# A change to a kernel

A Trainium2 kernel in Tile. Each change is traced through the code before it is run; then its result is given, and at the end why.

## The inputs

The reference program's inputs, by name, type and shape:

~~~text
x: float32 [4, 512, 512]
ctx_1024: float32 [4, 512, 256]
mask_BxS2_bf1: bool [4, 512]
L0_attn_Wq_w: float32 [512, 512]
L0_attn_Wq_b: float32 [512]
L0_attn_Wk_w: float32 [32, 512]
L0_attn_Wk_b: float32 [32]
L0_attn_Wv_w: float32 [32, 512]
L0_attn_Wv_b: float32 [32]
L0_xattn_Wq: float32 [128, 256]
L0_xattn_bq: float32 [128]
L0_xattn_Wk: float32 [128, 256]
L0_xattn_bk: float32 [128]
L0_ffn_gate_up_packed: int32 [2816, 64]
L0_ffn_gate_up_scales: float16 [4, 2816]
L0_ffn_down_packed: int32 [512, 176]
L0_ffn_down_scales: float16 [11, 512]
L1_attn_Wqkv_w: float32 [1536, 512]
L1_attn_Wqkv_b: float32 [1536]
L1_attn_out_w: float32 [512, 512]
L1_attn_out_b: float32 [512]
L1_xattn_Wq: float32 [512, 2048]
L1_xattn_Wk: float32 [256, 1024]
L1_xattn_Wv: float32 [256, 1024]
L1_xattn_Wo: float32 [2048, 512]
L1_ffn_Wr: float32 [32, 512]
L1_ffn_U: float32 [32, 512, 16]
L1_ffn_V: float32 [32, 16, 512]
L1_ffn_attr: float32 [32, 32]
L1_ffn_Wa: float32 [1, 32]
~~~

## The kernel

This version passes the check below. Parts that the changes do not touch are left out, as marked.

~~~python
import heapq
import math
from contextlib import ExitStack, nullcontext
import concourse.bass as bass
import concourse.tile as tile
from concourse import mybir
from concourse.masks import make_identity
from concourse._compat import with_exitstack
F32 = mybir.dt.float32
F32R = mybir.dt.float32r
F16 = mybir.dt.float16
BF16 = mybir.dt.bfloat16
U16 = mybir.dt.uint16
# ... lines 14 to 17 left out
AX = mybir.AxisListType
P = 128
NB = 4
S = 512
D = 512
QT = S // P
KC = D // P
NH = 16
HD = 32
HG = P // HD
CD = 256
CC = CD // P
FI = 1408
NI = FI // P
XH = 128
NS = 32
R = 16
LN_EPS = 1e-5
RMS_EPS = 1e-6
BIG = 1e30
# ... lines 38 to 44 stand in the diff
ADD0, ADD1 = 1, 0
BANKS = {"mm": 5, "sc": 2, "acc": 1}
Y = "acc", "mm", "mm", "mm"
TAGS = {"pj": "mm", "st": "mm"}
LN0, LN1 = 1.5, 1.5
SUMS = 6.5
# ... lines 51 to 62 stand in the diff
        self.tile, self.ops = tile, ops
    def _op(name):
        return lambda self, *a, **k: View(self.tile, self.ops + ((name, a, k),))
    __getitem__, rearrange, bitcast = _op("__getitem__"), _op("rearrange"), _op("bitcast")
    unsqueeze, to_broadcast = _op("unsqueeze"), _op("to_broadcast")
    def real(self):
        got = self.tile.real()
        for name, a, k in self.ops:
            got = getattr(got, name)(*a, **k)
        return got
    def dtype(self):
        got = self.tile.dtype
        for name, a, _ in self.ops:
            got = a[0] if name == "bitcast" else got
        return got
    def box(self):
        got = [(0, n) for n in self.tile.shape]
        for name, a, _ in self.ops:
            if name == "bitcast":
                continue
            if name == "__getitem__":
                for d, i in enumerate(a[0] if isinstance(a[0], tuple) else a):
                    if isinstance(i, slice):
                        lo, hi, _ = i.indices(self.tile.shape[d])
                    else:
                        lo, hi = i, i + 1
                    got[d] = lo, hi
            break
        return tuple(got)
class Tile_:
    def __init__(self, shape, dtype, make, key, cap):
        self.shape, self.dtype, self.make, self.key, self.cap = shape, dtype, make, key, cap
        self.got, self.seen, self.slot = None, [], None
    def real(self):
        if self.got is None:
            self.got = self.make(self.slot)
        return self.got
class Pool_:
    def __init__(self, pool, bufs, n):
        self.pool, self.bufs, self.n = pool, bufs, n
    def tile(self, shape, dtype, **k):
        tag = k.get("tag") or k["name"]
        def make(slot):
            where = {} if slot is None else {"tag": f"{tag}.{slot}", "bufs": 1}
            return self.pool.tile(list(shape), dtype, name=k["name"], **where)
# ... lines 108 to 114 stand in the diff
        self.tasks = []
        for e in ("tensor", "vector", "scalar", "gpsimd", "sync"):
            setattr(self, e, RecordedEngine(self, e))
    def add(self, engine, name, a, k):
        outs = [v for v in (a[0], k.get("accum_out")) if isinstance(v, View)]
        if name == "tensor_tensor_reduce":
# ... lines 121 to 129 stand in the diff
            self.tasks.append(t)
        t.calls.append((name, a, k))
# ... lines 132 to 143 stand in the diff
                keep.append((box, t, w))
                v.tile.seen = keep
class RecordedEngine:
    def __init__(self, rec, engine):
        self.rec, self.engine = rec, engine
    def __getattr__(self, name):
        return lambda *a, **k: self.rec.add(self.engine, name, a, k)
def width(v):
    n = 1
    for lo, hi in v.box()[1:]:
        n *= hi - lo
    return n
def cost(engine, name, outs, ins, k, nth):
    n = width((outs or ins)[0])
    narrow = any(v.dtype() in (U8, U16, F16, BF16) for v in (outs or ins)[:1])
    if engine == "sync" or name == "dma_start":
        lo, hi = (outs or ins)[0].box()[0]
        return 0.65, n * (hi - lo) * (2 if narrow else 4) / 360e3
    if engine == "tensor":
        f = ins[-1].dtype() == F32
# ... lines 164 to 174 stand in the diff
            return 0.04 + n * 0.00083, 0
        return 0.95 if n < 64 else 0.17 + n * 0.00206, 0
    if engine == "scalar":
        accum = k.get("accum_out") is not None
        return 0.05 + n * 0.00083 + 0.093 * max(extra, accum) + 0.135 * accum, 0
    if name == "reciprocal":
# ... lines 181 to 185 left out
    sb = all(v.tile.key[0] != "ps" for v in ins)
# ... lines 187 to 198 left out
def arrange(tasks):
    for t in tasks:
        t.left, t.next, t.start = len(t.preds), [], None
    for t in tasks:
        for p in t.preds:
# ... lines 204 to 210 stand in the diff
                    tile.key, {"n": 0, "lo": 0, "got": set(), "free": [(0.0, i) for i in range(tile.cap)], "wait": []}
                )
                tile.at, tile.tag, tile.live = tag["n"], tag, False
# ... lines 214 to 220 left out
    events, due = [], set()
    def wake(t, e):
        ev = max(t, free[e]), e
        if ev not in due:
            due.add(ev)
            heapq.heappush(events, ev)
    def arm(t):
        est = 0.0
        for p in t.preds:
            est = max(est, p.end + LATENCY[p.engine].get(t.engine, 0.0))
        heapq.heappush(future[t.engine], (est, t.n, t))
        wake(est, t.engine)
    def room(t, now):
        for tile in t.tiles:
            if tile.cap and not tile.live:
                tag = tile.tag
                n = tile.at - tag["lo"] - sum(1 for g in tag["got"] if g < tile.at)
                if len(tag["free"]) <= n:
                    tag["wait"].append(t.engine)
                    return None
                at = sorted(tag["free"])[n if STRICT else 0][0]
# ... lines 242 to 245 left out
    def take(t, now):
# ... lines 247 to 251 left out
                tag["got"].add(tile.at)
# ... lines 253 to 261 left out
        if t.engine == "sync":
            dma["free"] = max(dma["free"], t.end + 0.65) + t.delay
            t.end = dma["free"] + 0.9
            dma["ends"].append(t.end)
            if len(dma["ends"]) >= 8:
                free["sync"] = max(free["sync"], dma["ends"][-8])
        for tile in t.tiles:
            if tile.cap:
                tile.users -= 1
                tile.end = max(tile.end, t.end)
                if not tile.users:
                    heapq.heappush(tile.tag["free"], (tile.end + SLOT, tile.slot))
                    for e in tile.tag["wait"]:
                        wake(tile.end + SLOT, e)
# ... lines 276 to 278 left out
            if not u.left:
                arm(u)
        wake(free[t.engine], t.engine)
# ... lines 282 to 288 stand in the diff
        if now < free[e]:
            continue
        while future[e] and future[e][0][0] <= now:
# ... lines 292 to 299 stand in the diff
            back.append((n, t))
        for b in back:
            heapq.heappush(ready[e], b)
        if got:
            take(got, now)
            done.append(got)
        elif future[e]:
            wake(future[e][0][0], e)
    assert len(done) == len(tasks), (len(done), len(tasks))
    return done
@with_exitstack
def decoder_kernel(ctx: ExitStack, tc: tile.TileContext, a: dict, out: bass.AP):
# ... lines 312 to 314 left out
    def pool(name, bufs, n=None, **k):
        return Pool_(ctx.enter_context(tc.tile_pool(name=name, bufs=bufs or 1, **k)), bufs, n or name)
    base = pool("base", None)
    small = pool("small", 4)
    wp = pool("weights", WBUFS)
    tp_ = pool("tiles", TBUFS)
# ... lines 321 to 329 stand in the diff
    nc.scalar.dma_start(mask8, a["mask_col"])
    scales16 = base.tile([P, 2 * NI * KC], F16, name="scales16")
    nc.scalar.dma_start(scales16, a["gu_cols"])
    scales = base.tile([P, 2 * NI * KC], F32, name="scales")
    ident = base.tile([P, P], F32, name="ident")
    make_identity(real, ident.real())
    identr = base.tile([P, P], F32R, name="identr")
    nc.vector.tensor_copy(identr, ident)
    ones = base.tile([P, HD], F32, name="ones")
# ... lines 339 to 346 left out
    nc.gpsimd.iota(desc_i, pattern=[[-1, NS]], base=NS, channel_multiplier=0)
    desc = base.tile([P, NS], F32, name="desc")
    nc.vector.tensor_copy(desc, desc_i)
# ... lines 350 to 355 stand in the diff
        for j, fn in enumerate(fns):
            clock["n"] += 1
            heapq.heappush(plan, (t0 + (t1 - t0) * (j + 0.5) / len(fns), clock["n"], fn))
    def after(dt, fn):
        put(clock["now"] + dt, clock["now"] + dt, [fn])
    def urgent(n):
        return tc.high_priority(n) if n else nullcontext()
    def f32(t):
        return t.bitcast(F32)
    def T(dt=F32, shape=(P, S), name="t"):
        return tp_.tile(list(shape), dt, tag="t", name=name)
    def pair(shape=(P, S), name="p"):
        return T(F32R, shape, name + "h"), T(F32R, shape, name + "l")
    def psum(tag):
        tag = TAGS.get(tag, tag)
        return ps.tile([P, S], F32, tag=tag, name=tag, bufs=BANKS[tag])
    def mm(dst, pairs, start=True, stop=True):
        for i, (l, r) in enumerate(pairs):
            nc.tensor.matmul(
                dst, lhsT=l, rhs=r, start=start and i == 0, stop=stop and i == len(pairs) - 1
            )
    def three(dst, pairs, start=True, stop=True):
        got = []
        for (lh, ll), (rh, rl) in pairs:
            got += [(lh, rh), (lh, rl), (ll, rh)]
        mm(dst, got, start, stop)
    def at(pr, *ix):
        return pr[0][ix], pr[1][ix]
    def split(pr, src, bias=None, dt=0.3):
        hi, lo = pr
        def high():
          with urgent(UH):
            if bias is None:
                nc.scalar.copy(hi, src)
            else:
                nc.scalar.activation(hi, src, AF.Identity, bias=bias)
        def low():
          with urgent(UL):
            if bias is None:
                nc.vector.tensor_tensor(lo, src, f32(hi), ALU.subtract)
            else:
                nc.vector.scalar_tensor_tensor(lo, src, bias, f32(hi), ALU.add, ALU.subtract)
        after(dt, high)
        after(dt + 0.7, low)
    def split_sbuf(pr, src, dt, act=False):
        hi, lo = pr
        after(dt, lambda: nc.scalar.copy(hi, src) if act else nc.vector.tensor_copy(hi, src))
        after(dt + 0.8, lambda: nc.gpsimd.tensor_tensor(lo, src, f32(hi), ALU.subtract))
    def inv_sqrt(dst, src):
        nc.gpsimd.tensor_tensor(dst, src, mhalf, ALU.pow)
    def add_to_x(t, src):
        nc.vector.tensor_tensor(x[:, t, :], x[:, t, :], src, ALU.add)
    tok = lambda t: slice(t * P, (t + 1) * P)
    ALL = slice(None)
    stored, early = {}, []
    def split_weight(key, src, cols, keep=True, act=False):
        w = wp.tile([P, 2, S], F32R, tag="w", name="w")
        st = T(name="ws")
        nc.sync.dma_start(st if cols is None else st.rearrange("p (c o) -> p c o", c=cols), src)
        split_sbuf((w[:, 0, :], w[:, 1, :]), st, 3.5, act)
        if keep:
            stored[key] = dram.tile([P, 2, S], F32R, name=f"scr_{len(stored)}")
            after(8, lambda: nc.sync.dma_start(f32(stored[key]), f32(w)))
        return w
    def weight(t, key, src, cols=None, keep=False):
        got = {}
        def load():
# ... lines 423 to 435 stand in the diff
        return parts
    def chunks(w):
        return w.rearrange("(c p) o -> p c o", p=P)
    def layernorm_T(t0, t1, b, before=None):
        st = {"hT": [None] * KC, "h": [None] * QT}
        def stats(t):
            if t == 0:
                st["mv"] = small.tile([P, QT, 2], F32, name="mv")
            s6 = small.tile([P, 6], F32, name="s6")
            nc.vector.bn_stats(s6, x[:, b * QT + t, :])
            nc.vector.bn_aggr(st["mv"][:, t, :], s6)
        def rstd():
            var = small.tile([P, QT], F32, name="var")
            nc.vector.tensor_scalar(var, st["mv"][:, :, 1], LN_EPS, None, ALU.add)
            st["rstd"] = small.tile([P, QT], F32, name="rstd")
            inv_sqrt(st["rstd"], var)
        def norm(t):
            h = st["h"][t] = T(name="h")
            nc.vector.tensor_scalar(
                h,
                x[:, b * QT + t, :],
                st["mv"][:, t, 0:1],
                st["rstd"][:, t : t + 1],
                ALU.subtract,
                ALU.mult,
            )
        def turn(c):
            tp = psum("pj")
            for t in range(QT):
                nc.tensor.transpose(tp[:, tok(t)], st["h"][t][:, c * P : (c + 1) * P], ident)
            st["hT"][c] = pair(name="hT")
            split(st["hT"][c], tp)
        m, n = t0 + (t1 - t0) * 0.45, t0 + (t1 - t0) * 0.7
        put(t0, m, [lambda t=t: stats(t) for t in range(QT)])
        put(m, m, [rstd])
        put(m + 0.1, n, [lambda t=t: norm(t) for t in range(QT)])
        put(n, t1, [lambda c=c: turn(c) for c in range(KC)])
        return st["hT"]
    def context(t, b):
        cT = []
        def load(c):
            st = T(name="cst")
            nc.sync.dma_start(st, a["ctxT"][c * P : (c + 1) * P, b * S : (b + 1) * S])
            pr = pair(name="cT")
            split_sbuf(pr, st, 3.5)
            cT.append(pr)
        put(t, t + 1, [lambda c=c: load(c) for c in range(CC)])
        return cT
    def project(t0, t1, w, hT, n, done, tag="pj"):
        pieces(t0, t1, n, lambda k: (w(k), at(hT[k])), done, tag)
    def pieces(t0, t1, n, operands, done, tag="pj", wide=False):
        got = {}
# ... lines 488 to 498 left out
        got = [T(F32R, name="stack") for _ in range(HG)]
# ... lines 500 to 504 left out
        for part in range(2):
# ... lines 506 to 511 left out
    def group(t0, per, u, keys, values, done, on_dve, lead):
        def score(h, t):
            if h == 0 and t == 0:
                u["nm"] = small.tile([P, QT, HG], F32, name="nm")
            sc = psum("sc")
            nc.tensor.matmul(
                sc, lhsT=u["qs"][h][0:M0, tok(t)], rhs=keys(h)[0:M0, :], start=True, stop=True
# ... lines 519 to 521 left out
                    nc.vector.tensor_reduce(u["nm"][:, t, h : h + 1], sc, AX.X, ALU.max, negate=True)
            after(0.3, most)
        def maxima():
            nm = u["nm"]
# ... lines 526 to 528 left out
            def turn():
                tag = TAGS.get("pj", "pj")
                tp = ps.tile([P, S], F32R, tag=tag, name="pjm", bufs=BANKS[tag])
                for t in range(QT):
                    nc.tensor.transpose(
                        tp[0 : 2 * HG, tok(t)],
                        nms[:, t, :, :].rearrange("p h j -> p (h j)"),
                        identr,
                    )
                mT = T(F32R, name="mT")
                after(0.3, lambda: nc.scalar.copy(mT[0 : 2 * HG, :], f32(tp)[0 : 2 * HG, :]))
                for h in range(HG):
                    after(
                        0.9,
                        lambda h=h: nc.sync.dma_start(
                            f32(u["qs"][h])[M0 : M0 + 2, :], f32(mT)[2 * h : 2 * h + 2, :]
                        ),
                    )
            after(1.2, turn)
        u["pT"], u["acc"] = {}, [None] * HG
        def exps(k, h):
# ... lines 550 to 562 left out
            def add():
                if k == 1:
                    u["acc"][h] = T(name="acc")
                first = u["pT"][0, h] if k == 1 else u["acc"][h]
                eng = nc.vector if k == QT - 1 and h < on_dve else nc.gpsimd
                eng.tensor_tensor(u["acc"][h], first, pT, ALU.add)
# ... lines 569 to 584 left out
        def sums():
            pd = psum("pj")
            rows = [u["acc"]] + [[u["pT"][QT - 1, h] for h in range(HG)]] * (on_dve < 0)
            for n, row in enumerate(rows):
                for h in range(HG):
                    nc.tensor.matmul(
                        pd[h * HD : (h + 1) * HD, :],
# ... lines 592 to 596 left out
            done(u["oT"], pd)
        put(
            t0 - lead[0] * per,
            t0 - lead[1] * per,
            [lambda h=h, t=t: score(h, t) for h in range(HG) for t in range(QT)],
        )
        put(t0 - lead[1] * per + 1, t0 - lead[1] * per + 1, [maxima])
        put(t0, t0 + per, [lambda k=k, h=h: exps(k, h) for k in range(QT) for h in range(HG)])
        for k in range(QT):
            e = t0 + per * (4 * k + 5.5) / 16
# ... lines 607 to 612 stand in the diff
    wkv = weight(-25, "kv0", chunks(a["wkv0"]), KC)
    for b in range(NB):
        tb = now + 4 * b * per - (A0 + 0.25) * per
        hT = layernorm_T(tb - (0.25 + LN0) * per, tb - 0.25 * per, b)
        kv = {}
        def turn_values(kv=kv):
            pv = psum("pj")[:, 0 : QT * HD].rearrange("p (k e) -> p k e", k=QT)
            for k in range(QT):
                nc.tensor.transpose(pv[:, k, :], kv["vT"][M0:P, tok(k)], ident[M0:P, M0:P])
            kv["v"] = small.tile([P, QT, HD], F32, name="v", bufs=2)
            nc.vector.tensor_copy(kv["v"], pv)
        def keys_values(pk, kv=kv, turn_values=turn_values):
            ks = kv["ks"] = T(F32R, name="ks")
            nc.gpsimd.memset(f32(ks)[M0:P, :], 1.0)
            nc.scalar.activation(ks[0:M0, :], pk[0:M0, :], AF.Identity, bias=cols[0:M0, 4:5])
            r = slice(HD, 2 * HD)
            after(
# ... lines 630 to 635 left out
            nc.scalar.activation(
                kv["vT"][M0:P, :], pk[M0:P, :], AF.Identity, bias=cols[M0:P, 4:5]
            )
            after(2.5, turn_values)
        project(tb - 0.25 * per, tb, lambda k: wkv(slice(k * P, (k + 1) * P)), hT, KC, keys_values)
        for c in range(KC):
            t0 = now + (4 * b + c) * per
            u = {}
            def queries(pq, u=u, c=c):
                q = pair(name="q")
                split(q, pq, cols[:, c : c + 1], 2.5)
                u["qs"] = stacks(q, (0, 0, 1), 3.6)
            project(
                t0 - A0 * per - W0,
                t0 - A0 * per + W0,
                lambda k, c=c: wq0[k](slice(c * P, (c + 1) * P)),
                hT,
                KC,
                queries,
# ... lines 655 to 668 stand in the diff
                        nc.tensor.transpose(pon[:, tok(t)], oT[:, tok(t)], ident)
                    on = T(name="on")
                    def over():
                        nc.vector.tensor_tensor(
                            on.rearrange("p (g e) -> p g e", e=HD),
                            pon.rearrange("p (g e) -> p g e", e=HD),
                            rd.rearrange("p t h -> p (t h)")
                            .unsqueeze(2)
                            .to_broadcast([P, QT * HG, HD]),
                            ALU.mult,
                        )
                    def add():
                        xc = x[:, b * QT : (b + 1) * QT, c * P : (c + 1) * P]
                        nc.gpsimd.tensor_tensor(
                            xc, xc, on.rearrange("p (t e) -> p t e", t=QT), ALU.add
# ... lines 684 to 718 stand in the diff
            lambda: dve.tensor_scalar(
                w, w, shift, 0xF000, ALU.logical_shift_left, ALU.bitwise_and
            ),
            lambda: dve.tensor_scalar(f, w, 6, 0x3E00, ALU.logical_shift_right, ALU.bitwise_or),
            lambda: dve.tensor_scalar(g, fb, 0.25, -0.25, ALU.min, ALU.add),
# ... lines 724 to 790 stand in the diff
            if t % 2:
                nc.vector.tensor_copy(ys[t], y[t])
            else:
                nc.scalar.copy(ys[t], y[t])
        ss = small.tile([P, QT], F32, name="ss")
        rr = small.tile([P, QT], F32, name="rr")
        def square(t):
            sq = T(name="sq")
            nc.scalar.activation(sq, ys[t], AF.Square, accum_out=ss[:, t : t + 1])
        def root():
            ms = small.tile([P, QT], F32, name="ms")
            nc.vector.tensor_scalar(ms, ss, 1.0 / D, RMS_EPS / 256, ALU.mult, ALU.add)
            inv_sqrt(rr, ms)
        def add(t):
            xt = x[:, b * QT + t, :]
            nc.vector.scalar_tensor_tensor(xt, ys[t], rr[:, t : t + 1], xt, ALU.mult, ALU.add)
        for t in range(QT):
            after(1 + t, lambda t=t: square(t))
            after(8 + t, lambda t=t: add(t))
# ... lines 810 to 816 stand in the diff
        y = {}
        for i in range(NI):
            t0 = tb + i * per
            st = {}
            def silu(pg, st=st):
                st["g"] = T(name="sg")
                nc.scalar.activation(st["g"], pg, AF.Silu, scale=4.0)
            def times(pu, st=st):
                hm = T(name="hm")
                nc.vector.tensor_tensor(hm, st["g"], pu, ALU.mult)
# ... lines 827 to 883 stand in the diff
    def load_bias():
        bias_row["t"] = T(name="outb")
        nc.sync.dma_start(bias_row["t"], a["outb"].to_broadcast([P, D]))
    put(now - 3.2 * per, now - 3.2 * per, [load_bias])
    for b in range(NB):
        tb = now + 4 * b * per - (A1 + 0.2) * per
        hT = layernorm_T(tb - LN1 * per, tb, b)
        def add_bias(t, b=b):
            xt = x[:, b * QT + t, :]
            nc.gpsimd.tensor_tensor(xt, xt, bias_row["t"], ALU.add)
        put(tb + 0.1 * per, tb + 2 * per, [lambda t=t, f=add_bias: f(t) for t in range(QT)])
        wv = [
            weight(
                tb + (0.9 + 0.1 * c) * per,
                ("v1", c),
                a["wqkv1"][c * P : (c + 1) * P, 2 * D : 3 * D],
                keep=True,
            )
            for c in range(KC)
# ... lines 903 to 917 left out
        for c in range(KC):
            t0 = now + (4 * b + c) * per
            u = {}
            for j in range(2):
                n0 = j * D + c * P
                w = weight(
# ... lines 924 to 927 left out
                    keep=True,
# ... lines 929 to 947 left out
            def normalise(w, pd, c=c, oT=oT):
                rd = T(name="rdT")
# ... lines 950 to 974 left out
        for t in range(QT):
            to = te + 0.7 * per * (t + 0.5) / QT
            pieces(
# ... lines 978 to 981 left out
                lambda po, t=t, b=b: add_to_x(b * QT + t, po),
            )
    now += 16 * per
    per = PER_X1
    now += GAP_X1
    for b in range(NB):
        tb = now + NH * b * per
        cT = context(tb - 3.2 * per, b)
        hT = layernorm_T(tb - 1.9 * per, tb - 1.1 * per, b)
# ... lines 991 to 997 left out
        for g in range(4):
            tg = tb + 4 * g * per
            kv = {"k": [None] * 2, "v": [None] * 2}
            wk = weight(
# ... lines 1002 to 1005 left out
                keep=True,
            )
            wv = weight(
# ... lines 1009 to 1012 left out
                keep=True,
# ... lines 1014 to 1043 left out
            for i in range(4):
                h = 4 * g + i
                t0 = tg + i * per
                wq = weight(
# ... lines 1048 to 1051 left out
                    keep=True,
# ... lines 1053 to 1065 left out
                def score(t, u=u, kv=kv, i=i, mk=mk):
                    sc = psum("sc")
                    three(sc, [(at(u["q"], ALL, tok(t)), at(kv["k"][i // 2]))])
                    pe = u["pe"][t] = T(name="pe")
                    nm = small.tile([P, 1], F32, name="nmc", bufs=6)
# ... lines 1071 to 1075 left out
                    den = small.tile([P, 1], F32, name="denc", bufs=6)
# ... lines 1077 to 1080 left out
                def scale(t, u=u):
                    rec = small.tile([P, 1], F32, name="recc", bufs=6)
# ... lines 1083 to 1085 left out
                def turn(k, u=u):
                    tp = psum("st")
                    for t in range(QT):
                        nc.tensor.transpose(
                            tp[:, tok(t)], u["pe"][t][:, k * P : (k + 1) * P], ident
                        )
                    u["pT"][k] = pair(name="pT")
                    split(u["pT"][k], tp)
# ... lines 1094 to 1114 left out
            wo = [
                weight(
# ... lines 1117 to 1119 left out
                    keep=True,
# ... lines 1121 to 1123 left out
            def project_out(t, b=b, oT=oT, wo=wo):
                po = psum("pj")
# ... lines 1126 to 1129 left out
    per = PER_R1
    now += GAP_R1
    r1 = {}
    def prepare():
# ... lines 1134 to 1145 left out
        wr = r1["wr"] = tuple(
            small.tile([P, KC, NS], F32R, name=f"wr{j}", bufs=1) for j in range(2)
# ... lines 1148 to 1160 left out
    def slots(name):
        return small.tile([P, QT, NS], F32, name=name, bufs=2)
# ... lines 1163 to 1173 left out
    for b in range(NB):
        t0 = now + b * per
        hT = layernorm_T(t0 - 2.1 * per, t0 - 1.5 * per, b)
# ... lines 1177 to 1187 left out
        def gates(u=u):
# ... lines 1189 to 1191 left out
            sc = slots("scn")
# ... lines 1193 to 1195 left out
            o1 = first_max(sc, m1, "o1")
# ... lines 1197 to 1215 left out
        def inner(t, u=u, hT=hT):
            pu = psum(("acc", "st")[t % 2])
            three(pu, [(at(hT[c], ALL, tok(t)), wu[c]()) for c in range(KC)])
            gu = u["gu"][t] = T(name="gu")
# ... lines 1220 to 1225 left out
        def turn(c, u=u):
            tp = psum("st")
            for t in range(QT):
                nc.tensor.transpose(tp[:, tok(t)], u["gu"][t][:, c * P : (c + 1) * P], ident)
            u["gT"][c] = pair(name="gT")
            split(u["gT"][c], tp)
        def outer(t, u=u, b=b):
            po = psum("pj")
# ... lines 1234 to 1243 left out
    for key, src, c in early:
# ... lines 1245 to 1255 left out
    done = arrange(nc.tasks)
# ... lines 1257 to 1266 left out
def _layout(i):
# ... lines 1268 to 1276 left out
    got = {
        "x": i["x"],
        "ctxT": i["ctx_1024"].reshape(NB * S, CD).T,
        "mask_row": mask,
        "mask_col": mask.reshape(NB * QT, P).T,
        "cols": np.concatenate(
# ... lines 1283 to 1290 left out
        ),
        "outb": i["L1_attn_out_b"][None],
        "wq0": i["L0_attn_Wq_w"].T,
# ... lines 1294 to 1300 stand in the diff
        "wqkv1": i["L1_attn_Wqkv_w"].T,
        "wout1": i["L1_attn_out_w"].T,
        "xwq1": i["L1_xattn_Wq"],
# ... lines 1304 to 1307 left out
        "wu1": i["L1_ffn_U"].transpose(1, 0, 2).reshape(D, NS * R),
        "wrv1": i["L1_ffn_V"].reshape(NS * R, D),
# ... lines 1310 to 1326 left out
~~~

## The check

Each version is built for the chip and then run in the instruction-level simulator with its race detector on. The run must end, and the outputs must be finite and agree with the reference within bounds. A version can fail by a data race, a semaphore race, a deadlock, NaN or inf, wrong values, a read of memory that it has not written, or a refusal by the build. The simulator fills memory that was never written with NaN and refuses most reads of bytes that still belong to an earlier tile. Tile gives a tile its slot at its first write; tiles of one tag take their slots in the order in which the code first writes them, while other ready work may be reordered; a deadlock over slots is found when the kernel is built.

## Change 1, to the kernel above

~~~diff
--- before.py
+++ after.py
@@ -38,7 +38,8 @@
 TBUFS = 57
 WBUFS = 11
 START = 45.0
-PER_L0, PER_X0, PER_FF, PER_F1, PER_L1, PER_X1, PER_R1 = 16.5, 19.5, 7.8, 6.1, 22.5, 13.5, 25.0
+DQ = 100.0
+PER_L0, PER_X0, PER_F1, PER_L1, PER_X1, PER_R1 = 16.5, 12.5, 6.1, 22.5, 13.5, 25.0
 GAP_FF, GAP_L1, GAP_X1, GAP_R1 = 2.0, 14.0, 20.0, 50.0
 A0, A1 = 2.8, 2.2
 BL0, BL1 = (2.0, 1.0), (1.5, 0.6)
@@ -51,12 +52,17 @@
 OUT1 = 2.4
 UM, UE, UH, UL = 0, 0, 0, 0
 STRICT = False
+WARM = 0
+LOOK = {"tensor": 99999, "vector": 99999, "scalar": 99999, "gpsimd": 99999, "sync": 99999}
+T_X0, PER_A0 = 10.0, 60.0
+EARLY = "v1", "qk1", "o1"
+ACT_JIT = True
+EVAC = "AA01"
 PIN = "tensor", "vector", "scalar", "gpsimd", "sync"
 DEBUG = None
 W0, W1, WV, WO = 5.0, 0, 0, 0
-ACT_EARLY = True
+ACT_EARLY = False
 LEAD_FF = 8.0
-LEAD_DQ = 18.0
 M0 = 96
 class View:
     def __init__(self, tile, ops=()):
@@ -108,7 +114,7 @@
         return View(Tile_(shape, dtype, make, (self.n, tag), k.get("bufs", self.bufs)))
 class Task:
     def __init__(self, n, engine):
-        self.n, self.engine, self.calls, self.preds, self.tiles = n, engine, [], set(), set()
+        self.n, self.engine, self.calls, self.preds, self.tiles = n, engine, [], {}, {}
         self.time = self.delay = 0.0
 class Recorder:
     def __init__(self):
@@ -121,9 +127,10 @@
             outs.append(a[-1])
         ins = [v for v in a[1:] + tuple(k.values()) if isinstance(v, View)]
         ins = [v for v in ins if not any(v is o for o in outs)]
-        q0 = outs[0].box()[0][0] if name == "matmul" else 0
+        q0, q1 = outs[0].box()[0] if outs else (0, 0)
         last = self.tasks[-1] if self.tasks else None
-        if q0 and last.engine == "tensor":
+        beside = name == "matmul" and q1 - q0 == HD and last and last.engine == "tensor"
+        if beside and outs[0].tile in last.tiles:
             t = last
         else:
             t = Task(len(self.tasks), engine)
@@ -132,12 +139,12 @@
         t.time, t.delay = cost(engine, name, outs, ins, k, len(t.calls))
         for views, w in ((ins, False), (outs, True)):
             for v in views:
-                t.tiles.add(v.tile)
+                t.tiles[v.tile] = True
                 box, keep = v.box(), []
                 for b, u, uw in v.tile.seen:
                     meet = all(p < r and q < s for (p, s), (q, r) in zip(b, box))
                     if meet and (w or uw) and u is not t:
-                        t.preds.add(u)
+                        t.preds[u] = True
                     inside = all(q <= p and s <= r for (p, s), (q, r) in zip(b, box))
                     if not (w and inside):
                         keep.append((b, u, uw))
@@ -164,11 +171,11 @@
         if name == "transpose":
             return n * (2 if f else 1) / 2400 + 0.002, 0
         if nth > 1 or f:
-            return 0.854 + 0.025 * nth, 0
+            n = n / 2400 * (4 if f else 1)
+            return n + 0.025 * nth + (nth - 1) // 4 * n, 0
         return n / 2400 * (1 if n >= 256 else 4) + 0.002, 0
     if ins:
         n = min(n, width(ins[0])) if name == "reciprocal" else max(n, width(ins[0]))
-    n = min(n, 512)
     extra = sum(width(v) == 1 for v in ins[1:]) + (k.get('accum_out') is not None) * 0
     if engine == "gpsimd":
         if name == "memset":
@@ -204,7 +211,7 @@
             p.next.append(t)
     tags = {}
     for t in tasks:
-        for tile in sorted(t.tiles, key=id):
+        for tile in t.tiles:
             if tile.cap and not hasattr(tile, "users"):
                 tile.users, tile.end = 0, 0.0
                 tag = tags.setdefault(
@@ -282,7 +289,7 @@
     for t in tasks:
         if not t.left:
             arm(t)
-    done = []
+    done, low = [], 0
     while events:
         now, e = heapq.heappop(events)
         due.remove((now, e))
@@ -292,8 +299,14 @@
             _, n, t = heapq.heappop(future[e])
             heapq.heappush(ready[e], (n, t))
         back, got = [], None
+        while low < len(tasks) and tasks[low].start is not None:
+            low += 1
         while ready[e]:
             n, t = heapq.heappop(ready[e])
+            if n > low + LOOK[e]:
+                back.append((n, t))
+                wake(now + 0.3, e)
+                break
             if room(t, now):
                 got = t
                 break
@@ -321,9 +334,8 @@
     dram = pool("scratch", None, space=bass.MemoryType.DRAM)
     ps = pool("ps", 1, space=PSUM)
     x = base.tile([P, NB * QT, D], F32, name="x")
-    for b in range(NB):
-        for t in range(QT):
-            nc.sync.dma_start(x[:, b * QT + t, :], a["x"][b, t * P : (t + 1) * P, :])
+    for t in range(QT):
+        nc.sync.dma_start(x[:, t, :], a["x"][0, t * P : (t + 1) * P, :])
     cols = base.tile([P, 19], F32, name="cols")
     nc.scalar.dma_start(cols, a["cols"])
     mask8 = base.tile([P, NB * QT], U8, name="mask8")
@@ -350,6 +362,10 @@
     nc.vector.tensor_copy(scales, scales16)
     maskf = base.tile([P, NB * QT], F32, name="maskf")
     nc.vector.tensor_copy(maskf, mask8)
+    if WARM:
+        wm = View(Tile_((P, S), F32, lambda slot: ps.pool.tile([P, S], F32, name="warm", tag="sc.0", bufs=1), ("ps", "warm"), None))
+        for n in range(WARM):
+            nc.tensor.matmul(wm[:, 0:P], lhsT=ident, rhs=ident, start=True, stop=True)
     plan = []
     clock = {"now": 0.0, "n": 0}
     def put(t0, t1, fns):
@@ -423,13 +439,10 @@
             if key in stored:
                 got["w"] = wp.tile([P, 2, S], F32R, tag="w", name="w")
                 nc.sync.dma_start(f32(got["w"]), f32(stored[key]))
-            elif key[0] == "ff":
-                got["w"] = wp.tile([P, 2, S], F32R, tag="w", name="w")
-                dequant(key[1], key[2], got["w"])
             else:
-                got["w"] = split_weight(key, src, cols, keep)
+                got["w"] = split_weight(key, src, cols, keep, act=ACT_JIT and keep)
         put(t, t, [load])
-        if keep:
+        if keep and key[0] in EARLY:
             early.append((key, src, cols))
         def parts(sl=ALL):
             return got["w"][:, 0, sl], got["w"][:, 1, sl]
@@ -607,6 +620,63 @@
             put(e, e, [lambda k=k: weigh(k)])
         e = t0 + per + SUMS
         put(e, e, [sums])
+    for b in range(1, NB):
+        put(
+            -12 + b,
+            -12 + b,
+            [
+                lambda b=b: nc.sync.dma_start(
+                    x[:, b * QT : (b + 1) * QT, :], a["x"][b].rearrange("(t p) d -> p t d", p=P)
+                )
+            ],
+        )
+    mixing = {}
+    wx = weight(T_X0 - 5, ("x0",), chunks(a["wx0"]), CC)
+    for b in range(NB):
+        t0 = T_X0 + b * PER_A0
+        cT = context(t0 - 4, b)
+        u = {"qk": [None] * 2, "at": [None] * QT}
+        def both(pq, j, u=u):
+            u["qk"][j] = pair(name="qk")
+            split(u["qk"][j], pq, cols[:, 5 + j : 6 + j], 1.3)
+        for j in range(2):
+            project(
+                t0 + 1.5 * j,
+                t0 + 1.5 * j,
+                lambda k, j=j: wx(slice(k * 2 * P + j * P, k * 2 * P + (j + 1) * P)),
+                cT,
+                CC,
+                lambda pq, j=j, both=both: both(pq, j),
+            )
+        def energies(t, u=u):
+            sc = psum("sc")
+            three(sc, [(at(u["qk"][0], ALL, tok(t)), at(u["qk"][1]))])
+            nm = small.tile([P, 1], F32, name="nmx")
+            e = u["at"][t] = T(name="at")
+            den = small.tile([P, 1], F32, name="den")
+            rec = small.tile([P, 1], F32, name="rec")
+            after(
+                0.5, lambda: nc.vector.tensor_reduce(nm, sc, AX.X, ALU.max, negate=True)
+            )
+            after(
+                1.3, lambda: nc.scalar.activation(e, sc, AF.Exp, bias=nm, accum_out=den)
+            )
+            after(2.2, lambda: nc.vector.reciprocal(rec, den))
+            after(2.4, lambda: nc.vector.tensor_scalar(e, e, rec, None, ALU.mult))
+        def turn(k, u=u, b=b):
+            tp = psum("st")
+            for t in range(QT):
+                nc.tensor.transpose(tp[:, tok(t)], u["at"][t][:, k * P : (k + 1) * P], ident)
+            aT = pair(name="aT")
+            split(aT, tp)
+            mixing[b, k] = dram.tile([P, 2, S], F32R, name=f"mix_{b}_{k}")
+            for e in range(2):
+                after(
+                    2 + e,
+                    lambda e=e: nc.sync.dma_start(f32(mixing[b, k])[:, e, :], f32(aT[e])),
+                )
+        put(t0 + 4.5, t0 + 7.5, [lambda t=t, f=energies: f(t) for t in range(QT)])
+        put(t0 + 10, t0 + 13, [lambda k=k, f=turn: f(k) for k in range(QT)])
     now = START
     per = PER_L0
     wq0 = [weight(-24 + c, ("q0", c), a["wq0"][c * P : (c + 1) * P, :]) for c in range(KC)]
@@ -655,14 +725,15 @@
             )
             def turn_back(oT, pd, b=b, c=c):
                 dT = T(name="dT")
+                d4 = T(name="d4")
                 after(1.0, lambda: nc.scalar.copy(dT, pd))
+                after(1.6, lambda: nc.sync.dma_start(d4[0:HG, :], dT[0:P:HD, :]))
                 rd = small.tile([P, QT, HG], F32, name="rd")
                 def sums_back():
-                    pdn = psum("pj")
+                    pdn = psum("pj")[:, 0 : QT * HG].rearrange("p (t h) -> p t h", t=QT)
                     for t in range(QT):
-                        nc.tensor.transpose(pdn[:, tok(t)], dT[:, tok(t)], ident)
-                    ds = pdn.rearrange("p (t h e) -> p t h e", t=QT, h=HG)[:, :, :, 0]
-                    after(0.5, lambda: nc.vector.reciprocal(rd, ds))
+                        nc.tensor.transpose(pdn[:, t, :], d4[0:HG, tok(t)], ident[0:HG, 0:HG])
+                    after(0.5, lambda: nc.vector.reciprocal(rd, pdn))
                 def weighted_back():
                     pon = psum("pj")
                     for t in range(QT):
@@ -684,35 +755,36 @@
                         )
                     after(0.8, over)
                     after(1.8, add)
-                after(2.5, sums_back)
-                after(3.2, weighted_back)
+                after(4.5, sums_back)
+                after(4.6, weighted_back)
             group(
                 t0, per, u, lambda h, kv=kv: kv["ks"], lambda h, k, kv=kv: kv["v"][:, k, :], turn_back, ADD0, BL0
             )
     now += 16 * per
-    def dequant(i, j, r):
-        w = T(U16, name="dw")
-        sc = T(F16, name="dsc")
-        if j < 2:
-            o = slice(j * FI + i * P, j * FI + (i + 1) * P)
-            for c in range(KC):
-                nc.sync.dma_start(
-                    w[:, c * P : (c + 1) * P],
-                    a["gu_packed"][c * HD : (c + 1) * HD, o]
-                    .unsqueeze(1)
-                    .to_broadcast([HD, 4, P]),
-                )
+    def dequant(i, down):
+        w = T(U16, (P, 2 * S), name="dw")
+        if down:
+            n = slice(0, S)
             nc.sync.dma_start(
-                sc.rearrange("p (c o) -> p c o", c=KC),
-                a["gu_scales"][:, o].unsqueeze(0).to_broadcast([P, KC, P]),
-            )
+                w[:, n],
+                a["dn_packed"][i * HD : (i + 1) * HD, :].unsqueeze(1).to_broadcast([HD, 4, D]),
+            )
+            sc = T(F16, name="dsc")
+            nc.sync.dma_start(sc, a["dn_scales"][i : i + 1, :].to_broadcast([P, D]))
         else:
-            nc.sync.dma_start(
-                w,
-                a["dn_packed"][i * HD : (i + 1) * HD, :].unsqueeze(1).to_broadcast([HD, 4, D]),
-            )
-            nc.sync.dma_start(sc, a["dn_scales"][i : i + 1, :].to_broadcast([P, D]))
-        f, g, v = T(U16, name="df"), T(BF16, name="dg"), T(name="dv")
+            n = slice(0, 2 * S)
+            for j in range(2):
+                for c in range(KC):
+                    nc.sync.dma_start(
+                        w[:, j * S + c * P : j * S + (c + 1) * P],
+                        a["gu_packed"][
+                            c * HD : (c + 1) * HD, j * FI + i * P : j * FI + (i + 1) * P
+                        ]
+                        .unsqueeze(1)
+                        .to_broadcast([HD, 4, P]),
+                    )
+        f, g = T(U16, (P, 2 * S), name="df"), T(BF16, (P, 2 * S), name="dg")
+        w, f, g = w[:, n], f[:, n], g[:, n]
         fb = f.bitcast(BF16)
         dve = nc.vector
         steps = [
@@ -724,67 +796,39 @@
             lambda: dve.tensor_tensor(g, fb, g, ALU.add),
             lambda: dve.tensor_scalar(w, w, 0x8000, None, ALU.bitwise_and),
             lambda: dve.tensor_tensor(w, w, g.bitcast(U16), ALU.bitwise_or),
-            lambda: dve.tensor_tensor(v, w.bitcast(BF16), sc, ALU.mult),
         ]
-        for n, step in enumerate(steps):
-            after(5 + 0.9 * n, step)
-        after(12, lambda: nc.scalar.copy(r[:, 0, :], v))
-        after(
-            13, lambda: nc.gpsimd.tensor_tensor(r[:, 1, :], v, f32(r)[:, 0, :], ALU.subtract)
-        )
-        if j == 2:
-            stored["ff", i, 2] = dram.tile([P, 2, S], F32R, name=f"ff_{i}")
-            after(17, lambda: nc.sync.dma_start(f32(stored["ff", i, 2]), f32(r)))
-            return
-        if j == 0:
-            stored["gu", i] = dram.tile([P, 2, S], F32R, name=f"gu_{i}")
-        plain = T(F32R, name="plain")
-        after(12.5, lambda: nc.scalar.copy(plain, w.bitcast(BF16)))
-        after(16, lambda: nc.sync.dma_start(f32(stored["gu", i])[:, j, :], f32(plain)))
+        for k, step in enumerate(steps):
+            after(5 + 0.9 * k, step)
+        key = "dn" if down else "gu", i
+        stored[key] = dram.tile([P, 2, S], F32R, name=f"{key[0]}_{i}")
+        r = {}
+        def parts():
+            r["r"] = wp.tile([P, 2, S], F32R, tag="w", name="w")
+            if down:
+                v = T(name="dv")
+                dve.tensor_tensor(v, w.bitcast(BF16), sc, ALU.mult)
+                nc.scalar.copy(r["r"][:, 0, :], v)
+                nc.gpsimd.tensor_tensor(r["r"][:, 1, :], v, f32(r["r"])[:, 0, :], ALU.subtract)
+            else:
+                nc.scalar.copy(r["r"].rearrange("p j o -> p (j o)"), w.bitcast(BF16))
+        after(11, parts)
+        after(13, lambda: nc.sync.dma_start(f32(stored[key]), f32(r["r"])))
     per = PER_X0
-    wx = weight(now - 1.9 * per, "x0", chunks(a["wx0"]), CC)
     for b in range(NB):
         t0 = now + b * per
-        cT = context(t0 - 1.7 * per, b)
-        u = {"qk": [None] * 2, "at": [None] * QT, "aT": [None] * QT}
-        def both(pq, j, u=u):
-            u["qk"][j] = pair(name="qk")
-            split(u["qk"][j], pq, cols[:, 5 + j : 6 + j])
-        for j in range(2):
-            project(
-                t0 - (1.35 - 0.15 * j) * per,
-                t0 - (1.2 - 0.15 * j) * per,
-                lambda k, j=j: wx(slice(k * 2 * P + j * P, k * 2 * P + (j + 1) * P)),
-                cT,
-                CC,
-                lambda pq, j=j, both=both: both(pq, j),
-            )
-        def energies(t, u=u):
-            sc = psum("sc")
-            three(sc, [(at(u["qk"][0], ALL, tok(t)), at(u["qk"][1]))])
-            nm = small.tile([P, 1], F32, name="nmx")
-            nc.vector.tensor_reduce(nm, sc, AX.X, ALU.max, negate=True)
-            e = u["at"][t] = T(name="at")
-            den = small.tile([P, 1], F32, name="den")
-            nc.scalar.activation(e, sc, AF.Exp, bias=nm, accum_out=den)
-            rec = small.tile([P, 1], F32, name="rec")
-            nc.vector.reciprocal(rec, den)
-            nc.vector.tensor_scalar(e, e, rec, None, ALU.mult)
-        def turn(k, u=u):
-            tp = psum("st")
-            for t in range(QT):
-                nc.tensor.transpose(tp[:, tok(t)], u["at"][t][:, k * P : (k + 1) * P], ident)
-            u["aT"][k] = pair(name="aT")
-            split(u["aT"][k], tp)
-        put(t0 - 0.9 * per, t0 - 0.5 * per, [lambda t=t, f=energies: f(t) for t in range(QT)])
-        put(t0 - 0.25 * per, t0 + 0.05 * per, [lambda k=k, f=turn: f(k) for k in range(QT)])
-        hT = layernorm_T(t0 - 0.6 * per, t0 - 0.1 * per, b)
-        def mix(t, u=u, b=b, hT=hT):
+        aT = [None] * KC
+        def load(k, aT=aT, b=b):
+            aT[k] = pair(name="aT")
+            for e in range(2):
+                nc.sync.dma_start(f32(aT[k][e]), f32(mixing[b, k])[:, e, :])
+        put(t0 - 0.9 * per, t0 - 0.3 * per, [lambda k=k, f=load: f(k) for k in range(KC)])
+        hT = layernorm_T(t0 - 1.3 * per, t0 - 0.05 * per, b)
+        def mix(t, b=b, hT=hT, aT=aT):
             po = psum(("acc", "st")[t % 2])
-            three(po, [(at(hT[c], ALL, tok(t)), at(u["aT"][c])) for c in range(KC)])
-            add_to_x(b * QT + t, po)
-        put(t0 + 0.2 * per, t0 + 0.95 * per, [lambda t=t, f=mix: f(t) for t in range(QT)])
-    now += NB * per
+            three(po, [(at(hT[c], ALL, tok(t)), at(aT[c])) for c in range(KC)])
+            after(2.4, lambda: add_to_x(b * QT + t, po))
+        put(t0, t0 + per, [lambda t=t, f=mix: f(t) for t in range(QT)])
+    now += NB * per + 2
     def rms_add(b, y):
         ys = [T(name="y") for _ in range(QT)]
         for t in range(QT):
@@ -810,7 +854,7 @@
         after(6, root)
     ff0 = now
     for b in range(NB):
-        per = PER_F1 if b else PER_FF
+        per = PER_F1
         tb = now
         now += NI * per + GAP_FF
         hT = layernorm_T(tb - 14, tb - 2, b)
@@ -827,57 +871,49 @@
                 hs = st["hs"] = pair(name="hs")
                 after(1.0, lambda: nc.scalar.copy(hs[0], hm))
                 after(1.6, lambda: nc.gpsimd.tensor_tensor(hs[1], hm, f32(hs[0]), ALU.subtract))
-            if b == 0:
-                ws = [
-                    weight(t0 + (0, 0.5, 1.6)[j] * per - LEAD_DQ, ("ff", i, j), None)
-                    for j in range(3)
-                ]
-                wd = ws[2]
-                for j in range(2):
-                    project(
-                        t0 + j * per / 2,
-                        t0 + (j + 1) * per / 2,
-                        lambda k, w=ws[j]: w(slice(k * P, (k + 1) * P)),
-                        hT,
-                        KC,
-                        (silu, times)[j],
-                        tag=("sc", "pj")[j],
-                    )
-            else:
-                wgu = weight(t0 - LEAD_FF, ("gu", i), None)
-                wd = weight(t0 + 1.6 * per - LEAD_FF, ("ff", i, 2), None)
-                def part(j, c, w=wgu, i=i, st=st, hT=hT, silu=silu, times=times):
-                    p = psum(("sc", "pj")[c % 2])
-                    vals = w(slice(c * P, (c + 1) * P))[j]
-                    mm(p, [(vals, hT[c][0]), (vals, hT[c][1])])
-                    n = (j * NI + i) * KC + c
-                    s = scales[:, n : n + 1]
-                    if c == 0:
-                        st[j] = T(name="gu")
-                    def scaled():
-                        if c == 0:
-                            nc.scalar.activation(st[j], p, AF.Copy, scale=s)
-                        else:
-                            nc.vector.scalar_tensor_tensor(
-                                st[j], p, s, st[j], ALU.mult, ALU.add
-                            )
-                    after(0.4, scaled)
-                    if c == KC - 1:
-                        after(1.2, lambda: (silu, times)[j](st[j]))
-                put(
-                    t0,
-                    t0 + per,
-                    [lambda j=j, c=c, f=part: f(j, c) for c in range(KC) for j in range(2)],
-                )
+            wgu = weight(t0 - LEAD_FF, ("gu", i), None)
+            wd = weight(t0 + 1.6 * per - LEAD_FF, ("dn", i), None)
+            def part(j, c, w=wgu, i=i, st=st, hT=hT, silu=silu, times=times):
+                p = psum(("sc", "pj")[c % 2])
+                vals = w(slice(c * P, (c + 1) * P))[j]
+                mm(p, [(vals, hT[c][0]), (vals, hT[c][1])])
+                n = (j * NI + i) * KC + c
+                s = scales[:, n : n + 1]
+                way = EVAC[c]
+                if way == "A":
+                    st[j, c] = T(name="gu")
+                def scaled():
+                    if way == "A":
+                        nc.scalar.activation(st[j, c], p, AF.Copy, scale=s)
+                    else:
+                        to = st[j, int(way)]
+                        nc.vector.scalar_tensor_tensor(to, p, s, to, ALU.mult, ALU.add)
+                after(0.4, scaled)
+                if c == KC - 1:
+                    if EVAC.count("A") == 2:
+                        one, two = (st[j, n] for n in range(KC) if EVAC[n] == "A")
+                        after(
+                            1.2,
+                            lambda: nc.gpsimd.tensor_tensor(one, one, two, ALU.add),
+                        )
+                    after(1.2, lambda: (silu, times)[j](st[j, 0]))
+            put(
+                t0,
+                t0 + per,
+                [lambda j=j, c=c, f=part: f(j, c) for c in range(KC) for j in range(2)],
+            )
             def outer(t, i=i, st=st, w=wd, y=y):
                 if i == 0:
                     y[t] = psum(Y[t])
                 three(y[t], [(at(st["hs"], ALL, tok(t)), w())], i == 0, i == NI - 1)
-            o = t0 + (OUT1 if b else 1.6) * per
+            o = t0 + OUT1 * per
             put(o, o + per, [lambda t=t, f=outer: f(t) for t in range(QT)])
-        f = tb + (NI + (OUT1 if b else 1.6)) * per + 0.1
+        f = tb + (NI + OUT1) * per + 0.1
         put(f, f, [lambda b=b, y=y: rms_add(b, y)])
-    ff_rest = ff0 + NI * PER_FF, now - 40
+    ff_rest = ff0 + NI * per, now - 40
+    for i in range(NI):
+        t = DQ + (ff0 + NI * per - 45 - DQ) * i / NI
+        put(t, t, [lambda i=i: dequant(i, False), lambda i=i: dequant(i, True)])
     per = PER_L1
     now += GAP_L1
     bias_row = {}
@@ -1294,7 +1330,6 @@
         "wkv0": np.concatenate([kw, kw, kw, i["L0_attn_Wv_w"].T], axis=1),
         "wx0": np.concatenate([i["L0_xattn_Wq"].T, i["L0_xattn_Wk"].T], axis=1),
         "gu_packed": halves(i["L0_ffn_gate_up_packed"]).T,
-        "gu_scales": i["L0_ffn_gate_up_scales"],
         "gu_cols": i["L0_ffn_gate_up_scales"].reshape(KC, 2 * NI, P).transpose(2, 1, 0).reshape(P, -1),
         "dn_packed": halves(i["L0_ffn_down_packed"]).T,
         "dn_scales": i["L0_ffn_down_scales"],
~~~

### Trace

1. Hunks in order.
- Constants: `DQ`, `LOOK`, `EARLY`, `EVAC = "AA01"`, `WARM = 0`, `ACT_JIT`; `PER_FF` and `LEAD_DQ` are removed.
- `Task.preds` and `tiles` become dicts. The matmul merge rule becomes `beside`. `cost` is retimed. `arrange` gains a look-ahead limit.
- `x`: only batch 0 loads up front; batches 1 to 3 load at plan times -11, -10, -9.
- `weight` loses the `"ff"` branch; `early` takes only keys in `EARLY`.
- New early cross-attention block: tags "t", "sc", "mm", small `nmx`/`den`/`rec`, DRAM `mix_b_k`.
- `turn_back`: new `d4`, a DMA from `dT[0:P:HD, :]`, 4-partition transposes into `pdn`.
- `dequant(i, down)`: [128, 1024] 2-byte tiles, a "w" tile, DRAM `gu_i`/`dn_i`.
- X0 phase reloads `aT` from `mixing`. The FF phase always reads `stored`. The dequant schedule is new. `gu_scales` is dropped.

2. Removed names. `PER_FF`, `LEAD_DQ` and `a["gu_scales"]` lose every printed use in the same diff. `scales` comes from `gu_cols`, which stays. `WARM = 0` skips its block. `n > low + 99999` needs a ready task 100,000 recorded tasks beyond the oldest unstarted one, and even then it only defers that task.

3. Recorder. `q0, q1 = outs[0].box()[0]` reads `got[0]`, defined for every view. In `sums`, `pd[h*HD:(h+1)*HD]` spans 32 partitions. The first matmul starts a new task, because `pd` is not in `last.tiles`, and the later ones merge into it. Merging only groups calls. Dependencies still come from the boxes: `dT[0:P:HD, :]` gives `indices(128)` = (0, 128), the whole tile, so the DMA follows the copy. In `dequant`, `w[:, n]` then `.bitcast` gives box (0,128)×(0,512) or ×(0,1024), which covers the bytes used.

4. Is `x` written before it is read? `tb = 45 + 66b - 3.05*16.5`: b=0 gives -5.3, with layernorm from -34.2, reading only `x[:, 0:4]`, which is loaded at the top. For b=1, `tb` = 60.7 and layernorm starts at 31.8, after the load at -11. Destination [128, 4, 512] matches `"(t p) d -> p t d"` of [512, 512].

5. Early cross-attention, b=0: `wx` loads at 5. Its key `("x0",)` is not in `stored`, so `split_weight` writes hi at 8.5 and lo at 9.3. `context(6, 0)` loads at 6.25 and 6.75, with splits finished by 11.05 (6.75 + 3.5 + 0.8). The j=0 projection is placed at t0 = 10.0, and `cT[0]` hi is recorded at 9.75 and lo at 10.55, `cT[1]` at 10.25 and 11.05.
Question: do the j=0 matmuls get recorded before the splits of `cT`? `project(t0+1.5j, t0+1.5j, ...)` has a zero-width window. If `pieces` records at 10.0, it reads `cT[0]` lo, `cT[1]` hi and `cT[1]` lo before they are written.

6. Rechecking step 5 against the constants: `cT = context(t0 - 4, b)` gives t=6. `put(6, 7, 2 fns)` gives 6.25 and 6.75. `split_sbuf(pr, st, 3.5)` gives hi at 9.75 and 10.25, lo at 10.55 and 11.05. The body of `pieces` (lines 488 to 498) is left out, so the times at which it records are not printed. Its window arguments are both 10.0. Every printed scheduler call, `put(t0, t1, fns)`, places work at `t0 + (t1-t0)*(j+0.5)/len`, which is 10.0 for a zero-width window.
In the passing version the context came at t0 - 1.7·19.5 = t0 - 33.15, with splits done by t0 - 28.1, and the projection's window ran from t0 - 26.3. The X1 phase has `tb - 3.2*per`, 43 ahead. The margin of at least +1.8 has become -1.05.

7. What follows from an early read. `Recorder.add` adds a predecessor only for entries already in `v.tile.seen`. At 10.0, `cT[0][1]`, `cT[1][0]` and `cT[1][1]` have none, so the matmuls get no predecessor on them. The later copy and subtract meet the recorded read and take the matmul as their predecessor (`meet and (w or uw)`). The emitted order is therefore read first, write after. Those matmuls read "t" tiles that nothing has written under that name. This happens for every b, since the offsets are relative to t0. The j=1 projection at 11.5 comes after 11.05 and is clean.

8. Rest of the block. `split(..., 1.3)` writes hi at +1.3 and lo at +2.0, so qk[1] is done at about 13.5. `energies` run at 14.9 to 17.1, and the last scale is at 19.5. `turn` starts at 20.4. The stores at +2 and +3 follow the split at +0.3 and +1.0. `nm`, `e`, `den` and `rec` are written in order 0.5, 1.3, 2.2, 2.4, with 4 bufs for 4 trips. The last `mixing` store, b=3, is at about 206. The first reload is at 309 - 11.

9. `turn_back`. `dT` is written at 1.0, `d4[0:4]` at 1.6, and read at 4.5. The partition step sits in dim 0 of a DMA operand and selects rows 0, 32, 64 and 96, one per head. The Trainium skill, "DMA: Bandwidth & Descriptors", forbids partition steps only in later dims; whether the builder takes a dim-0 step of 32 it does not say. Each transpose takes [4,128] to [128,4] with `ident[0:4,0:4]`, fp32, filling columns 0 to 15. `rd` [128,4,4] matches `pdn`.

10. `dequant`. [128,1024] × 2 B = 2048 B equals the "t" slot, so no space grows. For gu, 8 DMAs cover 1024 columns. For down, only columns 0:512 are written and read. Six steps end at 9.5, `parts` runs at 11, the store at 13. `stored[key]` is set at entry, and loads must be recorded after +13. `ff0` = 309 + 50 + 2 = 361, and after the loop `per` = 6.1. So t_i = 100 + 283.1·i/11, and i=10 gives 357.4, stored at 370.4. Its `wgu` load is at 361 + 61 - 8 = 414. For i=0: 113 against 353.

11. FF. With `EVAC`, c=0 and c=1 create tiles, c=2 adds into `st[j,0]` and c=3 into `st[j,1]`. At c=3, `scaled` runs at +0.4. The gpsimd add, on SBUF only, and then silu both sit at +1.2, ordered by `clock["n"]`. `silu` receives `st[0,0]`, and `times` for j=1 comes 0.76 later. All four chunks are summed.

12. Weighing. Steps 8 to 11 close on their offsets. The strided-partition DMA is a possible refusal that no printed line decides. The j=0 projection at 10.0 against `cT` writes recorded at 10.25 to 11.05 is the one printed conflict, and it is the same on every schedule. It rests on `pieces` staying within its window and adding no delay above 1.05. The forecast is a read of unwritten `cT` tiles in the first early projection, ahead of any wrong value.

Verdict before the run: it reads memory that it has not written, or goes out of bounds (chance of passing: 35 in 100).

### Result

The version read memory that it had not written, or went out of bounds.

~~~text
RuntimeError: Attempt to read data for sbuf tensor cTl_298 (id: 73) accessed memory that's uninitialized
~~~

## Trying a fix

Steps 5 to 7 found it: `cTl_298` is a low half from `pair(name="cT")`. The message likely means `cT[0]`'s, whose subtract is recorded at 10.55, after the projection at 10.0. `context` must start more than 1.05 earlier, leaving later offsets as they are.

~~~diff
--- before.py
+++ after.py
@@ -635,5 +635,5 @@
     for b in range(NB):
         t0 = T_X0 + b * PER_A0
-        cT = context(t0 - 4, b)
+        cT = context(t0 - 7, b)
         u = {"qk": [None] * 2, "at": [None] * QT}
         def both(pq, j, u=u):
~~~

For batch 0 the loads now fall at 3.25 and 3.75 and the last low half at 8.05, before the projection at 10.0; `wx` is complete at 9.3. Every later batch keeps that margin. Context tiles live slightly longer among the 57 "t" slots. The main risk is hidden: weights no longer in `EARLY` are now split just in time, and their load times stand in left-out lines. Chance of passing: 66 in 100.

The patched version passed the check.

The run confirms that the patch cures the fault: moving `context` to `t0 - 7` records the context splits of batch 0 by 8.05, and those of every batch by t0 - 1.95, with the change kept whole. The projection's time of 10.0 rests on the left-out body of `pieces`. It was not run on a chip. The context tiles are claimed earlier, the only thing given up. The run passed with the just-in-time weights that the forecast feared; their load times rest on left-out lines, so their margins stay uncounted.

## Why change 1 failed

The deciding rule comes from the code: `Recorder.add` takes predecessors only from entries already in `v.tile.seen`, so a read recorded before the first write gets no edge to it, and the later write waits for the read. Before the change the splits ended at t0 - 28.1 and the projection's window began at t0 - 26.3, which kept the write ahead.

On a chip the matmuls would consume stale SBUF bytes, since the code emits them before the write (not run).

The trace in hindsight. The forecast was right, by the real cause; steps 5 to 7 decided it. Step 6 rested on the left-out body of `pieces`; the failing run shows that it adds no delay that covers the gap. Step 11 holds: `times`, the j=1 call, follows `silu` of j=0 by 6.1/8 = 0.76. Step 8 pairs its names and times wrongly: `den` is written with `e` at 1.3, `rec` at 2.2, and 2.4 rescales `e`, which is a "t" tile and not one of the 4-buffer small tiles; the slip did not touch the verdict. The doubt in step 9 about `dT[0:P:HD, :]` is settled for the build and the simulator, since the patched version keeps it; the chip was not run.

To carry over. When a block is moved in a kernel whose dependencies come from recording order, add up the plan time of each deferred write (`put` offset plus `after` delays) and compare it with the plan time of the first read that is meant to see that write.
